# A change to a kernel

A Trainium2 kernel in raw Bass. Each change is traced through the code before it is run; then its result is given, and at the end why.

## The inputs

The reference program's inputs, by name, type and shape:

~~~text
x: float32 [6250, 256]
src: int32 [100000]
dst: int32 [100000]
L0_gnn_W1: float32 [256, 512]
L0_gnn_b1: float32 [512]
L0_gnn_W2: float32 [512, 256]
L0_gnn_b2: float32 [256]
L0_ffn_Wr: float32 [256, 8]
L0_ffn_br: float32 [8]
L0_ffn_W1: float32 [8, 256, 256]
L0_ffn_b1: float32 [8, 256]
L0_ffn_g1: float32 [8, 256]
L0_ffn_be1: float32 [8, 256]
L0_ffn_m1: float32 [8, 256]
L0_ffn_v1: float32 [8, 256]
L0_ffn_W2: float32 [8, 256, 256]
L0_ffn_b2: float32 [8, 256]
L0_ffn_g2: float32 [8, 256]
L0_ffn_be2: float32 [8, 256]
L0_ffn_m2: float32 [8, 256]
L0_ffn_v2: float32 [8, 256]
L0_ffn_Wo: float32 [8, 256, 256]
L0_ffn_bo: float32 [8, 256]
~~~

## The kernel

This version passes the check below. Parts that the changes do not touch are left out, as marked.

~~~python
from contextlib import ExitStack
import concourse.bass as bass
from concourse import mybir
F32 = mybir.dt.float32
F16 = mybir.dt.float16
I32 = mybir.dt.int32
ALU = mybir.AluOpType
ACT = mybir.ActivationFunctionType
AX = mybir.AxisListType
ENG = mybir.EngineType
P = 128
N = 6250
D = 256
# ... lines 14 to 18 left out
BINS = -(-N // P)
LAST = N - (BINS - 1) * P
NPAD = BINS * P
EP, EF = 125, 800
# ... lines 23 to 30 left out
NENT = BOUND
NPAIR = NENT // 2
HE = NENT // 2
# ... lines 34 to 45 left out
def entry_plan():
# ... lines 47 to 58 left out
    flat = [p for step in plan for place in step for p in place]
    order = iter(range(PRO_PAIRS, done))
    plan = [[[next(order) for _ in place] for place in step] for step in plan]
    assert nhalf(0) == 1 and done == NPAIR and len(flat) == NPAIR - PRO_PAIRS
# ... lines 63 to 71 left out
def bank_users(plan):
    users = [("E", p) for p in range(PRO_PAIRS)]
    for x, places in enumerate(plan + [[[]] * 5]):
        for at in range(5):
            if at == 2 and x:
                users.append(("L", x - 1, 0))
            if at == 4 and x and halves_of(x - 1) == 2:
                users.append(("L", x - 1, 1))
            users += [("E", p) for p in places[at]]
# ... lines 81 to 87 left out
WS = 64.0
BN_NAMES = ["b1", "g1", "be1", "m1", "v1", "b2", "g2", "be2", "m2", "v2"]
def build(nc, x, src, dst, gW1, gb1, gW2, gb2, Wr, br, bn, W1, W2, Wo, bo, out):
    xn_dram = nc.dram_tensor("xn_hilo", (NPAD, 2 * D), F16, kind="Internal").ap()
    x_dram = nc.dram_tensor("x_whole_bins", (NPAD, D), F32, kind="Internal").ap()
    with ExitStack() as ctx:
        def sb(name, shape, dt):
            return ctx.enter_context(nc.sbuf_tensor(name, shape, dt))
# ... lines 96 to 99 left out
        acc = sb("acc", [P, BINS, D], F32)
        accf = acc[:].rearrange("p b d -> p (b d)")
        wsp = [sb(f"wsplit{l}", [P, EX, KD, 2, D], F16) for l in range(3)]
        wrs = sb("wrs", [P, KD, 2, EX], F16)
        gbuf = sb("gbuf", [P, SLOTS, 2 * D], F16)
        onehot = sb("onehot", [P, SLOTS, P], F16)
# ... lines 106 to 115 left out
        b3 = sb("b3", [3, D], F16)
        b3r = sb("b3r", [3, 2], F32)
        ones3 = sb("ones3", [3, P], F16)
        bosb = sb("bosb", [3 * EX, D], F32)
        bo3 = sb("bo3", [3 * EX, D], F16)
# ... lines 121 to 123 left out
        ident = sb("ident", [P, P], F32)
        iota_row = sb("iota_row", [P, P], F16)
# ... lines 126 to 128 left out
        yT = sb("yT", [P, 2, 2, KD, GT * P], F16)
        zz = sb("zz", [P, 2, 2, GT * P], F32)
        h1 = sb("h1", [P, 2, 2, KD, GT * P], F16)
        h2 = sb("h2", [P, 2, 2, KD, GT * P], F16)
# ... lines 133 to 145 left out
        wh = sb("wh", [P, GT, EX], F16)
        w3 = sb("w3", [P, GT, 3 * EX], F32)
        wT = sb("wT", [3 * EX, GT * P], F16)
        lowrow = sb("lowrow", [3 * EX, 2], F32)
        bolow = sb("bolow", [3 * EX, D], F32)
        junk = sb("junk", [P, EF], F16)
# ... lines 152 to 157 left out
        xrs = sb("xrs", [P, BINS], F32)
        xnm = sb("xnm", [P, BINS], F32)
# ... lines 160 to 165 stand in the diff
        pcoli = sb("pcoli", [P, NBLK], I32)
        pcol = sb("pcol", [P, NBLK], F32)
# ... lines 168 to 175 left out
        bbc = sb("bbc", [BINS, P], F32)
# ... lines 177 to 180 left out
        wst = h2[:].rearrange("p q a k n -> p (q a k n)").bitcast(F32).rearrange(
            "p (s k n) -> p s k n", s=4, k=KD)
        nst = onehot[:].rearrange("p e n -> p (e n)")[:, 0:4 * 2 * D].rearrange("p (s d) -> p s d", s=4)
# ... lines 184 to 188 left out
        cbi = nst[:, 0, 0:2 * (BINS + 1)].bitcast(I32)
        cbf = nst[:, 1, 0:2 * (BINS + 1)].bitcast(F32)
# ... lines 191 to 193 left out
        Mm = gb32[:, 2 * NENT:3 * NENT]
        bk = hT[:].rearrange("p k n -> p (k n)")[:, 0:NENT]
# ... lines 196 to 198 left out
        srcs = yt32[:, 1024:1024 + NENT]
        h132 = h1[:].rearrange("p a b k n -> p (a b k n)").bitcast(F32)
# ... lines 201 to 206 stand in the diff
        b1b = yt32[:, 1024:1024 + KH * P].rearrange("p (c n) -> p c n", c=KH)
        PA = ps("PA", [P, 2, 512])
        PB = ps("PB", [P, 2, 512])
        PT = ps("PT", [P, 2, 512])
        PN = ps("PN", [P, 2, D])
        PL = ps("PL", [P, 2, D])
        SHARED = (PN, PL, PT[:, 1, :].rearrange("p (a d) -> p a d", a=2))
        PQ = PT[:, 0, :]
        PQk = PQ.rearrange("p (k n) -> p k n", k=KD)
# ... lines 216 to 222 stand in the diff
            "xt_in0", "xt_in1", "x2_ready", "hs_ready", "hT_done", "hT_sb", "lin_done", "sd_ready", "y_ready",
            "yT_done", "yhi_ready", "ylo_ready", "lg_done", "ex_ready", "w_ready", "wT_done", "wT_sb",
            "bo_done", "bo_added", "l1_done", "l2_done", "l3_done", "z1_ready", "z2_ready", "lo1_ready", "lo2_ready",
            "y3_added", "out0", "out1", "ord_ready", "mem0")}
        wst_in = [sem(f"wst_in{i}") for i in range(4)]
# ... lines 228 to 232 left out
        for st in range(EX * G):
            for h in range(halves_of(st)):
                third[st, h] = len(third) + 1
        def loads_upto(g):
# ... lines 237 to 242 stand in the diff
        block = ctx.enter_context(nc.Block())
        NW = 3 * EX + 1
        def piece(n):
            if n == 3 * EX:
                return Wr.rearrange("(k p) e -> p k e", p=P), EX, wrs[:, :, 0, :], wrs[:, :, 1, :]
            l, e = n // EX, n % EX
            w = (W1, W2, Wo)[l]
            return w[e].rearrange("(k p) n -> p k n", p=P), D, wsp[l][:, e, :, 0, :], wsp[l][:, e, :, 1, :]
        @block.sync
        def _(sp):
            sp.dma_start(edges[0:EP, 0, :], src.rearrange("(p n) -> p n", p=EP)).then_inc(s["edges_in"], 16)
            sp.dma_start(edges[0:EP, 1, :], dst.rearrange("(p n) -> p n", p=EP)).then_inc(s["edges_in"], 16)
            sp.wait_ge(s["mem0"], 1)
            for c in range(4):
                sp.dma_start(acc[:, 12 * c:12 * c + 12, :], x[12 * c * P:(12 * c + 12) * P, :].rearrange(
                    "(t p) d -> p t d", p=P)).then_inc(s["x_in"], 16)
            sp.dma_start(acc[0:LAST, BINS - 1, :], x[(BINS - 1) * P:N, :]).then_inc(s["x_in"], 16)
            sp.wait_ge(s["x_in"], 16 * 5)
            for c in range(4):
                sp.dma_start(x_dram[12 * c * P:(12 * c + 12) * P, :].rearrange("(t p) d -> p t d", p=P),
                             acc[:, 12 * c:12 * c + 12, :]).then_inc(s["x_stored"], 16)
            sp.dma_start(x_dram[(BINS - 1) * P:NPAD, :], acc[:, BINS - 1, :]).then_inc(s["x_stored"], 16)
            sp.dma_start(gw1, gW1.rearrange("(k p) n -> p k n", p=P)).then_inc(s["gnnw_in"], 16)
            sp.dma_start(gw2, gW2.rearrange("(k p) n -> p k n", p=P)).then_inc(s["gnnw_in"], 16)
            for j, a in enumerate(bn):
                sp.dma_start(prm[:, j, :], a.rearrange("e (k p) -> (e k) p", p=P)).then_inc(s["small_in"], 16)
            for i in range(3):
                sp.dma_start(bosb[i * EX:(i + 1) * EX, :], bo).then_inc(s["small_in"], 16)
            sp.dma_start(br1[:], br.rearrange("(a n) -> a n", a=1)).then_inc(s["small_in"], 16)
            sp.dma_start(b2r[:], gb2.rearrange("(a n) -> a n", a=1)).then_inc(s["small_in"], 16)
            with nc.allow_non_contiguous_dma(reason="512 biases, once"):
                sp.dma_start(b1c[:], gb1.rearrange("(c p) -> p c", p=P)).then_inc(s["small_in"], 16)
            def load_weights(pieces):
                for n in pieces:
                    w, width, _, _ = piece(n)
                    if n >= 4:
                        sp.wait_ge(s["whi_ready"], n - 3)
# ... lines 280 to 293 stand in the diff
                    skip_runtime_bounds_check_because=IN_RANGE)
                for i in range(GS[g]):
                    sp.dma_start(xt[:, g % 2, i, :], x_dram[bass.ds(b[i] * P, P), :]).then_inc(s[f"xt_in{g % 2}"], 16)
            def store(g):
                _, b = nc.values_load_multi_w_load_instructions(
                    ordi[0:1, FIRST[g]:FIRST[g + 1]], engines=[ENG.SP], min_val=0, max_val=BINS - 1,
                    skip_runtime_bounds_check_because=IN_RANGE)
                sp.wait_ge(s["y3_added"], all_thirds(EX * g + EX - 1))
                for i in range(GS[g]):
                    sp.dma_start(out[bass.ds(b[i] * P, P), :], xt[:, g % 2, i, :]).then_inc(s[f"out{g % 2}"], 16)
            load_x(0)
            load_x(1)
            for g in range(G):
                store(g)
                if g + 2 < G:
                    sp.wait_ge(s[f"out{g % 2}"], loads_upto(g))
                    load_x(g + 2)
            for g in (G - 2, G - 1):
                sp.wait_ge(s[f"out{g % 2}"], loads_upto(g))
        @block.gpsimd
        def _(pool):
            c = [0]
            def step(ins):
                c[0] += 1
                ins.then_inc(s["consts"], 1)
            pool.memset(acc[:, BINS - 1, :], 0.0).then_inc(s["mem0"], 1)
            step(pool.memset(ident[:], 0.0))
            step(pool.iota(pidx[:], pattern=[[0, 1]], base=0, channel_multiplier=1))
            step(pool.iota(iri[:], pattern=[[1, P]], base=0, channel_multiplier=0))
            step(pool.iota(pcoli[:], pattern=[[1, NBLK]], base=0, channel_multiplier=NBLK))
            step(pool.memset(ones[:], 1.0))
            step(pool.memset(epsln[:], EPS_LN))
            step(pool.memset(epsbn[:], EPS_BN))
            step(pool.memset(cnt[:], 0.0))
            step(pool.iota(cbi, pattern=[[P, BINS + 1]], base=0, channel_multiplier=0))
            step(pool.iota(iotk.bitcast(I32), pattern=[[1, NENT]], base=0, channel_multiplier=0))
            pool.wait_ge(s["consts"], 10)
            step(pool.affine_select(out=ident[:], in_=ident[:], compare_op=ALU.not_equal, fill=1.0, base=0,
                                    pattern=[[-1, P]], channel_multiplier=1))
            step(pool.tensor_copy(iota_row[:], iri[:]))
            step(pool.tensor_copy(pcol[:], pcoli[:]))
            step(pool.tensor_copy(bcol[:], pidx[:]))
            step(pool.tensor_copy(tk, iotk.bitcast(I32)))
# ... lines 337 to 342 stand in the diff
                split[0] += 1
                ins.then_inc(s["bo_split"], 1)
                pool.wait_ge(s["bo_split"], split[0])
            high, low = nst[0:3 * EX, 2, 0:D], bolow[:]
            pool.wait_ge(s["small_in"], 16 * 16)
            bias(pool.tensor_scalar(lowrow[:, 1:2], bcol[0:3 * EX, :], 2 * EX - 0.5, None, ALU.is_gt))
            bias(pool.tensor_scalar(lowrow[:, 0:1], lowrow[:, 1:2], -1.0, 1.0, ALU.mult, ALU.add))
            bias(pool.tensor_copy(high, bosb[:]))
            bias(pool.tensor_tensor(low, bosb[:], high, ALU.subtract))
            bias(pool.tensor_scalar(low, low, lowrow[:, 1:2], None, ALU.mult))
            bias(pool.tensor_scalar(bosb[:], high, lowrow[:, 0:1], None, ALU.mult))
            bias(pool.tensor_tensor(bo3[:], bosb[:], low, ALU.add))
            pool.memset(ones3[:], 1.0).then_inc(s["b3_const"], 1)
            for i in range(2):
# ... lines 357 to 381 stand in the diff
                    pool.wait_ge(s["ord_ready"], 1)
                if k >= SLOTS and k % 2 == 0:
                    pool.wait_ge(s["ent_done"], k // 2 - RING + 1)
                pool.indirect_dma_start(gbuf[:, k % SLOTS, :], None, xn_dram,
                                        bass.IndirectOffsetOnAxis(dsti[:, k:k + 1], 0)).then_inc(gat[k % SLOTS], 16)
# ... lines 387 to 393 stand in the diff
                nc.scalar.activation(junk[0:EP, :], srcf[0:EP, :], ACT.Sign, bias=cntb[0:EP, b:b + 1],
                                     accum_out=cnt[0:EP, b:b + 1]).then_inc(s["counted"], 1)
            act.wait_ge(s["small_in"], 16 * 16)
            for l in range(2):
                nc.scalar.activation(prw[:, l, 0, :], prm[:, 5 * l + 4, :], ACT.Sqrt,
                                     bias=epsbn[0:2 * EX, :]).then_inc(s["bn_sqrt"], 1)
            act.wait_ge(s["x_in"], 16 * 5)
            jk = junk[:, 0:D]
            for t in range(BINS):
# ... lines 403 to 406 left out
                nc.scalar.activation(jk, acc[:, t, :], ACT.Copy, accum_out=sums[:, t:t + 1]).then_inc(s["x_summed"], 1)
            def weights_high(pieces):
                for n in pieces:
                    _, width, hi, _ = piece(n)
                    act.wait_ge(wst_in[n % 4], 16 * (n // 4 + 1))
# ... lines 412 to 418 stand in the diff
                prep(nc.scalar.activation(b1b[:, c, :], ones[:], ACT.Copy, scale=b1c[:, c:c + 1]))
            act.wait_ge(s["prep_pe"], 1)
            prep(nc.scalar.activation(w1T.rearrange("p c n -> p (c n)"), PT[:].rearrange("p a n -> p (a n)"), ACT.Copy))
            act.wait_ge(s["prep_pe"], 2)
            prep(nc.scalar.activation(W12[:], PN[:], ACT.Copy))
            prep(nc.scalar.activation(brb[:], PL[:, 1, 0:EX], ACT.Copy))
            nc.scalar.activation(b12[:], PL[:, 0, :], ACT.Copy).then_inc(s["b12_ready"], 1)
            act.wait_ge(s["b12_ready"], 1)
            act.wait_ge(s["b3_const"], 3)
            def b3_high(values, i):
                nc.scalar.activation(b3[:], values, ACT.Copy).then_inc(s["b3_part"], 1)
                act.wait_ge(s["b3_part"], i + 1)
                nc.scalar.activation(b3m[:], b3[:], ACT.Copy, scale=b3r[:, i:i + 1]).then_inc(s["b3_high"], 1)
            b3_high(b12[0:3, :], 0)
            act.wait_ge(s["prep_pe"], 3)
            for l in range(2):
                prep(nc.scalar.activation(bns[:, l, :], PT[:, 0, 32 * l:32 * l + 16], ACT.Copy))
                prep(nc.scalar.activation(bnt[:, l, :], PT[:, 0, 32 * l + 16:32 * l + 32], ACT.Copy))
            act.wait_ge(s["nmean_ready"], 1)
            for t in range(BINS):
# ... lines 439 to 442 left out
                nc.scalar.activation(jk, acc[:, t, :], ACT.Square, bias=nmean[:, t:t + 1],
                                     accum_out=sqs[:, t:t + 1]).then_inc(s["x_squared"], 1)
            act.wait_ge(s["x_squared"], BINS)
            nc.scalar.activation(xsd[:], sqs[:], ACT.Sqrt, bias=epsln[:], scale=1.0 / D).then_inc(s["xsd_ready"], 1)
            act.wait_ge(s["b3_rest"], 1)
# ... lines 448 to 460 stand in the diff
            def rows(g):
                act.wait_ge(s["acc_done"], min(2 * pairs_for(g), NENT))
                _, b = nc.values_load_multi_w_load_instructions(
# ... lines 464 to 467 left out
                for i in range(GS[g]):
                    nc.scalar.activation(hs[:, i, :], accf[:, bass.ds(b[i] * D, D)], ACT.Copy).then_inc(s["hs_ready"], 1)
            def rows_T(g, half):
# ... lines 471 to 474 left out
                nc.scalar.activation(hT[:, :, 2 * half * P:2 * half * P + w], PQk[:, :, 0:w], ACT.Copy).then_inc(s["hT_sb"], 1)
            def deviation(g):
                act.wait_ge(s["var_ready"], g + 1)
                nc.scalar.activation(sd[:, 0:GS[g]], mv[:, 0:GS[g], 1], ACT.Sqrt, bias=epsln[:]).then_inc(s["sd_ready"], 1)
            def normalise(g):
                act.wait_ge(s["nmr_ready"], g + 1)
                act.wait_ge(s["hT_done"], halves_upto(g + 1, -1))
                for i in range(GS[g]):
                    nc.scalar.activation(hs[:, i, :], xt[:, g % 2, i, :], ACT.Identity, bias=nmr[:, i:i + 1],
                                         scale=rstd[:, i:i + 1]).then_inc(s["y_ready"], 1)
            def y_high(g, half):
                w = len(bins_of(g, half)) * P
                act.wait_ge(s["yT_done"], halves_upto(g, half))
                nc.scalar.activation(yT[:, g % 2, 0, :, 2 * half * P:2 * half * P + w], PQk[:, :, 0:w],
                                     ACT.Copy).then_inc(s["yhi_ready"], 1)
            def exps(g):
                act.wait_ge(s["max_ready"], g + 1)
                for i in range(GS[g]):
                    nc.scalar.activation(ew[:, i, :], lg[:, i, :], ACT.Exp, bias=nmx[:, i:i + 1],
                                         accum_out=es[:, i:i + 1]).then_inc(s["ex_ready"], 1)
            def weights_T(g):
                act.wait_ge(s["wT_done"], g + 1)
                nc.scalar.activation(wT[:, 0:GS[g] * P], PQ[0:3 * EX, 0:GS[g] * P], ACT.Copy).then_inc(s["wT_sb"], 1)
            def z1(x, h):
# ... lines 499 to 503 left out
                nc.scalar.activation(h1[:, e % 2, 0, h, 0:w], PA[:, h, 0:w], ACT.Relu, bias=sh, scale=sc)
                nc.scalar.activation(PA[:, h, 0:w], PA[:, h, 0:w], ACT.Relu, bias=sh,
                                     scale=sc).then_inc(s["z1_ready"], 1)
            def z2(x, h):
# ... lines 508 to 510 left out
                    act.wait_ge(s["l3_done"], all_thirds(x - 2))
                sc, sh = bns[:, 1, 2 * e + h:2 * e + h + 1], bnt[:, 1, 2 * e + h:2 * e + h + 1]
                nc.scalar.activation(h2[:, e % 2, 0, h, 0:w], PB[:, h, 0:w], ACT.Relu, bias=sh, scale=sc)
# ... lines 514 to 520 stand in the diff
            deviation(0)
            normalise(0)
            for half in range(nhalf(0)):
                y_high(0, half)
            act.wait_ge(s["wlo_ready"], NW)
# ... lines 526 to 557 left out
        def _(dve):
# ... lines 559 to 573 left out
            def batch_norm():
# ... lines 575 to 582 left out
                for l in range(2):
                    b_, g_, be_, m_ = [prm[:, 5 * l + i, :] for i in range(4)]
                    own(V.tensor_tensor(prw[:, l, 1, :], prw[:, l, 1, :], g_, ALU.mult), False)
                    own(V.tensor_tensor(prw[:, l, 0, :], b_, m_, ALU.subtract), l == 1)
                own(V.tensor_scalar(prw[:, :, 2, :], prw[:, :, 1, :], 1.0 / WS, None, ALU.mult), False)
                own(V.tensor_tensor(prw[:, :, 3, :], prw[:, :, 0, :], prw[:, :, 1, :], ALU.mult))
# ... lines 589 to 597 left out
            def halves(src_, dst_, width, m, mirror):
                a = src_[:, 0:width].rearrange("p (b m) -> p b m", m=m)
                o = dst_[:, 0:width].rearrange("p (b m) -> p b m", m=m)
# ... lines 601 to 609 left out
            def schedule():
                nS = [0]
                def st(ins, wait=True):
                    nS[0] += 1
                    ins.then_inc(s["sched_dve"], 1)
                    if wait:
                        dve.wait_ge(s["sched_dve"], nS[0])
                dve.wait_ge(s["sched_pe"], 1)
                st(V.tensor_scalar(smi[:, 0:2], PL[0:BINS, 0, 0:2], -0.5, E_EDGES / 2.0, ALU.mult, ALU.add))
                st(V.tensor_scalar(smi[:, 2:3], smi[:, 0:1], 7, None, ALU.logical_shift_right), False)
                st(V.tensor_scalar(sm[:, 0:1], smi[:, 1:2], 127.0, None, ALU.add))
                st(V.tensor_copy(smi[:, 3:4], sm[:, 0:1]))
                st(V.tensor_scalar(smi[:, 4:5], smi[:, 3:4], 7, None, ALU.logical_shift_right))
                st(V.tensor_copy(sm[:, 1:2], smi[:, 2:3]), False)
                st(V.tensor_copy(sm[:, 2:3], smi[:, 4:5]), False)
                st(V.memset(sm[:, 4:5], 1.0))
                st(V.tensor_tensor(sm[:, 3:4], sm[:, 2:3], sm[:, 1:2], ALU.subtract))
                st(V.scalar_tensor_tensor(out=sm[:, 5:6], in0=sm[:, 3:4], scalar=64.0, in1=bcol[0:BINS, :],
                                          op0=ALU.mult, op1=ALU.add))
                st(V.tensor_scalar(mb[:], ones[0:BINS, 0:BINS], sm[:, 5:6], None, ALU.mult))
                assert nS[0] == SCHED_B
                yield
                dve.wait_ge(s["sched_pe"], 2)
                st(V.tensor_scalar(Lm[:], PL[0:BINS, 0, 0:BINS], sm[:, 5:6], None, ALU.is_gt))
                yield
                dve.wait_ge(s["sched_pe"], 3)
                st(V.tensor_copy(sm[:, 6:8], PL[0:BINS, 1, 0:2]))
                st(V.tensor_tensor(sm[:, 8:9], sm[:, 6:7], sm[:, 3:4], ALU.add), False)
                st(V.tensor_tensor(sm[:, 9:10], sm[:, 1:2], sm[:, 6:7], ALU.subtract), False)
                st(V.tensor_scalar(Rm[:], iota_row[0:BINS, 0:BINS], sm[:, 7:8], None, ALU.is_equal), False)
                st(V.tensor_scalar(bbc[:], ones[0:BINS, :], bcol[0:BINS, :], None, ALU.mult))
                st(V.tensor_scalar(dbc[:], ones[0:BINS, :], sm[:, 9:10], None, ALU.mult), False)
                st(V.tensor_scalar(Mm[0:BINS, :], iotk[0:BINS, :], sm[:, 6:7], None, ALU.is_ge))
                st(V.scalar_tensor_tensor(out=Mm[0:BINS, :], in0=iotk[0:BINS, :], scalar=sm[:, 8:9],
                                          in1=Mm[0:BINS, :], op0=ALU.is_lt, op1=ALU.mult))
                assert nS[0] == SCHED_M
# ... lines 646 to 652 stand in the diff
                st(V.tensor_scalar(bofs[0:1, :, 0:EPC], bk[0:1, :].rearrange("p (c m) -> p c m", m=EPC), float(D),
                                   None, ALU.mult))
                assert nS[0] == SCHED_T
                yield
                dve.wait_ge(s["sched_pe"], 5)
                st(V.tensor_copy(ordi[0:1, 0:BINS], PN[0:1, 0, 0:BINS]))
                for blk in range(NBLK):
                    V.tensor_scalar(PmA[:, blk * SLOTS:(blk + 1) * SLOTS], tk[:, 0:SLOTS], pcol[:, blk:blk + 1], None,
                                    ALU.is_equal).then_inc(s["firsts"], 1)
                for blk in range(2):
                    V.tensor_scalar(Pm[blk % 2], tk[:, SLOTS:], pcol[:, blk:blk + 1], None,
# ... lines 664 to 670 stand in the diff
                V.tensor_scalar(gray[:, 2:3], pidx[:], 1, None, ALU.bitwise_and).then_inc(s["diag"], 1)
                dve.wait_ge(s["diag"], 3)
                for j in range(7):
# ... lines 674 to 676 left out
                V.tensor_scalar(sgn[:], gray[:, 2:10], -2.0, 1.0, ALU.mult, ALU.add).then_inc(s["diag"], 1)
                dve.wait_ge(s["diag"], 11)
                for j in range(7):
                    V.tensor_scalar(dsg[:, j, :], ident[:], sgn[:, 1 + j:2 + j], None, ALU.mult).then_inc(s["diag"], 1)
# ... lines 681 to 690 left out
            for level in range(1, 11):
                m = 1 << level
                width = -(-EF // m) * m
                if level == 6:
                    partition_signs()
                if level == 10:
                    V.tensor_scalar(keyf[1 - cur[0]], keyf[cur[0]], sgn[:, 0:1], None, ALU.mult).then_inc(s["sorted_step"], 1)
# ... lines 698 to 701 left out
                while d >= 2:
                    if level == 10 and d == 2:
                        last_step(keyf[cur[0]], keyf[1 - cur[0]], 2)
                    else:
                        halves(keyf[cur[0]], keyf[1 - cur[0]], width, d, d == m)
                    cur[0] = 1 - cur[0]
                    d //= 2
            pieces = schedule()
            for j in range(1, 8):
# ... lines 711 to 724 left out
                for d in range(j - 1, 0, -1):
                    if d == 1:
                        last_step(keyf[cur[0]], keyf[1 - cur[0]], 2)
# ... lines 728 to 733 stand in the diff
                if j in (5, 7):
                    next(pieces)
                o = keyf[1 - cur[0]]
                dve.wait_ge(s["turned"], 4 * (j - 1) + 3)
                V.tensor_copy(khalf[:], PB[:, 0, :]).then_inc(s["sorted_step"], 1)
# ... lines 739 to 741 left out
                compare(khalf[:], PB[:, 1, :], o[:, 0:512], o[:, 512:SW])
                cur[0] = 1 - cur[0]
                for d in range(9, 0, -1):
                    if d == 1 and j < 7:
                        last_step(keyf[cur[0]], keyf[1 - cur[0]], 2)
                    else:
                        halves(keyf[cur[0]], keyf[1 - cur[0]], SW, 1 << d, False)
# ... lines 749 to 755 stand in the diff
            def onehots(p):
                for k in (2 * p, 2 * p + 1):
# ... lines 758 to 769 left out
            dve.wait_ge(s["firsts"], NBLK + 3)
            V.tensor_copy(srcs[:, first_columns], srcs[:, first_columns].bitcast(I32)).then_inc(s["firsts"], 1)
# ... lines 772 to 779 stand in the diff
                                ALU.is_equal).then_inc(s["select"], 1)
                if blk == 3:
# ... lines 782 to 786 left out
            for i in range(2):
                V.tensor_copy(pat[:, SLOTS + i * RE:SLOTS + (i + 1) * RE], PT[:, i, 0:RE]).then_inc(s["select"], 1)
# ... lines 789 to 792 left out
            def other_rows():
# ... lines 794 to 798 left out
                V.scalar_tensor_tensor(out=srel[:, SLOTS:], in0=bk[:, SLOTS:], scalar=-float(P), in1=srcs[:, SLOTS:],
                                       op0=ALU.mult, op1=ALU.add).then_inc(s["select"], 1)
                dve.wait_ge(s["select"], NBLK + 6)
            regs = [None]
            def load_bins(c):
                _, regs[0] = nc.values_load_multi_w_load_instructions(
# ... lines 805 to 843 left out
            def shift(g):
# ... lines 845 to 847 left out
                V.scalar_tensor_tensor(out=nmr[:, 0:T], in0=mv[:, 0:T, 0], scalar=-1.0, in1=rstd[:, 0:T],
                                       op0=ALU.mult, op1=ALU.mult).then_inc(s["nmr_ready"], 1)
            def y_low(g, half):
# ... lines 851 to 853 left out
                V.tensor_tensor(yT[:, g % 2, 1, :, at_], PQk[:, :, 0:w], yT[:, g % 2, 0, :, at_],
                                ALU.subtract).then_inc(s["ylo_ready"], 1)
            def maxima(g):
                T = GS[g]
                dve.wait_ge(s["lg_done"], g + 1)
                for i in range(T):
                    own(V.scalar_tensor_tensor(out=lg[:, i, :], in0=PQ[:, i * EX:(i + 1) * EX], scalar=1.0 / WS,
                                               in1=brb[:], op0=ALU.mult, op1=ALU.add), i == T - 1)
                own(V.tensor_reduce(mx[:, 0:T], lg[:, 0:T, :], AX.X, ALU.max))
                V.tensor_scalar(nmx[:, 0:T], mx[:, 0:T], -1.0, None, ALU.mult).then_inc(s["max_ready"], 1)
            def router(g):
# ... lines 865 to 867 left out
                for i in range(T):
                    own(V.tensor_scalar(wn[:, i, :], ew[:, i, :], er[:, i:i + 1], None, ALU.mult), i == T - 1)
            def router_parts(g):
# ... lines 871 to 874 left out
                own(V.tensor_scalar(w64[:, g % 2, 0:T, :], wn[:, 0:T, :], 1.0 / WS, None, ALU.mult))
                own_at[g] = count[0]
                V.tensor_tensor(w3[:, 0:T, EX:2 * EX], wn[:, 0:T, :], wh[:, 0:T, :], ALU.subtract).then_inc(s["w_ready"], 1)
# ... lines 878 to 885 left out
            def lo1(x, h):
                e, w = x % EX, GS[x // EX] * P
                dve.wait_ge(s["z1_ready"], 2 * x + h + 1)
                V.tensor_tensor(h1[:, e % 2, 1, h, 0:w], PA[:, h, 0:w], h1[:, e % 2, 0, h, 0:w],
                                ALU.subtract).then_inc(s["lo1_ready"], 1)
            def lo2(x, h):
                e, w = x % EX, GS[x // EX] * P
                dve.wait_ge(s["z2_ready"], 2 * x + h + 1)
                V.tensor_tensor(h2[:, e % 2, 1, h, 0:w], PB[:, h, 0:w], h2[:, e % 2, 0, h, 0:w],
                                ALU.subtract).then_inc(s["lo2_ready"], 1)
            def weigh(x, half):
# ... lines 897 to 907 left out
                for i in range(2 * half, min(2 * half + 2, T)):
                    ins = V.scalar_tensor_tensor(out=xt[:, par, i, :], in0=bank(("L", x, half))[:, i % 2, :],
                                                 scalar=w64[:, par, i, e:e + 1],
                                                 in1=xt[:, par, i, :], op0=ALU.mult, op1=ALU.add)
                ins.then_inc(s["y3_added"], 1)
            def weights_low(pieces):
                for n in pieces:
                    _, width, hi, lo = piece(n)
                    dve.wait_ge(s["whi_ready"], n + 1)
                    dve.wait_ge(s["wlo_ready"], n)
                    V.tensor_tensor(lo, wst[:, n % 4, :, 0:width], hi, ALU.subtract).then_inc(s["wlo_ready"], 1)
            for p in range(PRO_PAIRS):
                weights_low(range(W_FIRST + 2 * max(p - 2, 0), min(W_FIRST + 2 * max(p - 1, 0), NW)))
# ... lines 921 to 988 left out
        def _(pe):
            T_ = nc.tensor
# ... lines 991 to 997 stand in the diff
                                            gw1[:, k, c * P:(c + 1) * P], ident[:])
                last.then_inc(s["prep_pe"], 1)
                pe.wait_ge(s["prep_act"], KH + 1)
                for m in range(KD):
                    for c in range(KH):
                        T_.matmul(PN[:, m, :], w1T[:, c, m * P:(m + 1) * P], gw2[:, c, :], start=c == 0, stop=c == KH - 1)
                pe.wait_ge(s["small_in"], 16 * 16)
                for c in range(KH):
                    T_.matmul(PL[:, 0, :], b1b[:, c, :], gw2[:, c, :], start=c == 0, stop=False)
                T_.matmul(PL[:, 0, :], ones[0:1, :], b2r[:], start=False, stop=True)
                T_.matmul(PL[:, 1, 0:EX], ones[0:1, :], br1[:], start=True, stop=True).then_inc(s["prep_pe"], 1)
                pe.wait_ge(s["prep_dve"], 2)
                for l in range(2):
                    for q in range(2):
                        last = T_.transpose(PT[:, 0, (2 * l + q) * 16:(2 * l + q) * 16 + 16], prw[:, l, 2 + q, :],
                                            ident[0:2 * EX, 0:2 * EX])
                last.then_inc(s["prep_pe"], 1)
            upto = [0]
            def at(n):
                upto[0] = n
                return n
            def warm(bank):
                n = turn_at[sum(t <= upto[0] for t in turn_at)]
                if n - upto[0] < WARM_GAP:
                    return
# ... lines 1023 to 1029 stand in the diff
                warm(pa)
                for hf in range(2):
                    pe.wait_ge(s["sorted_step"], at(next(turn)))
                    for b in range(4 * hf, 4 * hf + 4):
                        last = T_.matmul(pa[:, b * P:(b + 1) * P], keyf[cur][:, b * P:(b + 1) * P], dsg[:, j - 1, :],
                                         start=True, stop=True)
                    last.then_inc(s["turned"], 1)
                if j == 5:
                    pe.wait_ge(s["sched_dve"], SCHED_B)
                    T_.matmul(PL[0:BINS, 0, 0:BINS], mb[:], ident[0:BINS, 0:BINS], start=True,
                              stop=True).then_inc(s["sched_pe"], 1)
                if j == 6:
# ... lines 1042 to 1062 stand in the diff
                    pe.wait_ge(s["counted"], BINS + 1)
                    T_.matmul(PL[0:BINS, 0, 0:1], cnt[:, 0:BINS], ones[:, 0:1], start=True, stop=True)
                    T_.matmul(PL[0:BINS, 0, 1:2], cnt[:, 1:BINS + 1], ones[:, 0:1], start=True,
                              stop=True).then_inc(s["sched_pe"], 1)
# ... lines 1067 to 1072 stand in the diff
            for blk in range(NBLK):
# ... lines 1074 to 1079 stand in the diff
                    last = T_.matmul(PT[:, i, 0:RE], keyf[SORTED_IN][:, blk * P:(blk + 1) * P],
                                     Pm[blk % 2][:, i * RE:(i + 1) * RE], start=blk == 0, stop=blk == NBLK - 1)
                last.then_inc(s["sched_pe"], 1)
# ... lines 1083 to 1091 left out
            def entries(p):
# ... lines 1093 to 1097 left out
                for i in range(2):
# ... lines 1099 to 1101 left out
                    T_.matmul(to[:, i, :], onehot[:, m, :], gbuf[:, m, 0:D], start=True, stop=False)
                    last = T_.matmul(to[:, i, :], onehot[:, m, :], gbuf[:, m, D:2 * D], start=False, stop=True)
                last.then_inc(s["ent_done"], 1)
            def rows_T(g, half):
# ... lines 1106 to 1110 left out
                for i in bins_of(g, half):
                    for k in range(KD):
                        last = T_.transpose(PQk[:, k, i % 2 * P:(i % 2 + 1) * P], hs[:, i, k * P:(k + 1) * P], ident[:])
                last.then_inc(s["hT_done"], 1)
            def linear(g, half):
# ... lines 1116 to 1118 left out
                for i in bins_of(g, half):
                    for k in range(KD):
                        T_.matmul(PQ[:, (i % 2) * D:(i % 2) * D + D], hT[:, k, i * P:(i + 1) * P],
                                  W12[:, k, :], start=k == 0, stop=False)
                    last = T_.matmul(PQ[:, (i % 2) * D:(i % 2) * D + D], ones3[:], b3[:],
                                     start=False, stop=True)
                last.then_inc(s["lin_done"], 1)
            def y_T(g, half):
# ... lines 1127 to 1130 left out
                for i in bins_of(g, half):
                    for k in range(KD):
                        last = T_.transpose(PQk[:, k, i % 2 * P:(i % 2 + 1) * P], hs[:, i, k * P:(k + 1) * P], ident[:])
                last.then_inc(s["yT_done"], 1)
            def logits(g):
                pe.wait_ge(s["yhi_ready"], halves_upto(g + 1, -1))
                pe.wait_ge(s["ylo_ready"], halves_upto(g + 1, -1))
                for i in range(GS[g]):
                    n = 0
                    for k in range(KD):
                        for wp, yp in PASSES:
                            last = T_.matmul(PQ[:, i * EX:(i + 1) * EX], yT[:, g % 2, yp, k, i * P:(i + 1) * P],
# ... lines 1143 to 1145 left out
            def weights_T(g):
                pe.wait_ge(s["w_ready"], g * 3 + 3)
                for i in range(GS[g]):
                    last = T_.transpose(PQ[0:3 * EX, i * P:(i + 1) * P], w3[:, i, :], ident[:])
                last.then_inc(s["wT_done"], 1)
            def biases(g, half):
# ... lines 1152 to 1154 left out
                for i in bins_of(g, half):
                    last = T_.matmul(PQ[:, (i % 2) * D:(i % 2) * D + D], wT[:, i * P:(i + 1) * P], bo3[:],
                                     start=True, stop=True)
                last.then_inc(s["bo_done"], 1)
            def L1(x, h):
# ... lines 1160 to 1164 left out
                for k in range(KD):
                    for wp, yp in PASSES:
                        last = T_.matmul(PA[:, h, 0:w], wsp[0][:, e, k, wp, h * P:(h + 1) * P],
# ... lines 1168 to 1170 left out
            def L2(x, h):
# ... lines 1172 to 1179 left out
                for k in range(KD):
                    for wp, yp in PASSES:
                        last = T_.matmul(PB[:, h, 0:w], wsp[1][:, e, k, wp, h * P:(h + 1) * P],
# ... lines 1183 to 1185 left out
            def L3(x, half):
# ... lines 1187 to 1193 left out
                for i in range(2 * half, min(2 * half + 2, GS[g])):
                    n = 0
                    for k in range(KD):
                        for wp, yp in PASSES:
                            last = T_.matmul(to[:, i % 2, :], h2[:, e % 2, yp, k, i * P:(i + 1) * P],
# ... lines 1199 to 1210 left out
            pe.wait_ge(s["wlo_ready"], NW)
# ... lines 1212 to 1260 left out
IN_RANGE = ("a bin is a sum of at most BINS - 1 ones of the schedule's masks, or the place of the one in a row "
# ... lines 1262 to 1265 left out
PLACES = {0: (), 1: (2,), 2: (0, 3), 3: (0, 2, 4), 4: (0, 1, 2, 4), 5: (0, 1, 2, 3, 4)}
SCHED_B = 11
# ... lines 1268 to 1273 stand in the diff
LOCAL_CUR = 56 % 2
SORTED_IN = (56 + 28 + 70) % 2
# ... lines 1276 to 1293 left out
~~~

## The check

Each version is built for the chip and then run in the instruction-level simulator with its race detector on. The run must end, and the outputs must be finite and agree with the reference within bounds. A version can fail by a data race, a semaphore race, a deadlock, NaN or inf, wrong values, a read of memory that it has not written, or a refusal by the build. The simulator fills memory that was never written with NaN and refuses most reads of bytes that still belong to an earlier tile.

## Change 1, to the kernel above

~~~diff
--- before.py
+++ after.py
@@ -160,6 +160,8 @@
         epsln = sb("epsln", [P, 1], F32)
         epsbn = sb("epsbn", [P, 1], F32)
         ones = sb("ones", [P, P], F32)
+        nid = sb("nid", [P, P], F16)
+        wid = sb("wid", [P, P], F32)
         pidx = sb("pidx", [P, 1], I32)
         gray = sb("gray", [P, 10], I32)
         sgn = sb("sgn", [P, 8], F32)
@@ -201,6 +203,7 @@
         Pm = [h132[:, i * NENT:i * NENT + 2 * RE] for i in range(2)]
         PmA = junk[:].bitcast(F32)[:, 0:NBLK * SLOTS]
         xt32 = xt[:].rearrange("p a t d -> p (a t d)")
+        nsx = xt32.bitcast(F16).rearrange("p (s d) -> p s d", s=8)
         gw1 = xt32[:, 0:KD * HID].rearrange("p (k n) -> p k n", k=KD)
         gw2 = xt32[:, 1024:1024 + KH * D].rearrange("p (k n) -> p k n", k=KH)
         w1T = hT[:].rearrange("p k n -> p (k n)").rearrange("p (c n) -> p c n", c=KH)
@@ -216,7 +219,7 @@
         s = {n: sem(n) for n in (
             "edges_in", "x_in", "gnnw_in", "small_in", "consts", "keys", "sorted_step", "turned", "diag",
             "srcf_ready", "counted", "x_summed", "nmean_ready", "x_squared", "var_ready", "xsd_ready", "xrs_ready",
-            "xnm_ready", "x_stored", "xn_ready", "xnhi_ready", "xnlo_ready", "nst_stored0", "nst_stored1",
+            "xnm_ready", "x_stored", "xn_ready", "xnhi_ready", "xnd_done", "wd_done", "xnlo_ready", "nst_stored0", "nst_stored1",
             "nst_stored2", "nst_stored3", "whi_ready", "wlo_ready",
             "prep_pe", "prep_dve", "prep_act", "firsts", "first_ready", "prep_own", "bn_sqrt", "sched_dve", "sched_pe", "b12_ready", "b3_const", "b3_part", "b3_high", "b3_rest",
             "oh_ready", "select", "own", "nmr_ready", "max_ready", "bo_split", "ent_done", "acc_done",
@@ -237,6 +240,10 @@
             return 16 * sum(GS[i] for i in range(g % 2, g + 1, 2))
         def all_thirds(x):
             return third[x, halves_of(x) - 1]
+        def rest(n):
+            return PT[:, n % 2, :].rearrange("p (a d) -> p a d", a=2)
+        def twos(n):
+            return range(2 * n, min(2 * n + 2, BINS))
         def bank(user):
             return SHARED[place_of[user] % len(SHARED)]
         turn_at = []
@@ -280,14 +287,18 @@
                         sp.wait_ge(s["wlo_ready"], n - 3)
                     sp.dma_start(wst[:, n % 4, :, 0:width], w).then_inc(wst_in[n % 4], 16)
             load_weights(range(W_FIRST + 4))
-            for t in range(BINS):
-                sp.wait_ge(s["xnhi_ready"], t + 1)
-                sp.wait_ge(s["xnlo_ready"], t + 1)
-                sp.dma_start(xn_dram[t * P:(t + 1) * P, :], nst[:, t % 4, :]).then_inc(s[f"nst_stored{t % 4}"], 16)
+            for n in range(TWOS):
+                w = len(twos(n))
+                sp.wait_ge(s["xnhi_ready"], n + 1)
+                sp.wait_ge(s["xnlo_ready"], n + 1)
+                sp.dma_start(xn_dram[2 * n * P:(2 * n + w) * P, :].rearrange("(t p) d -> p t d", p=P),
+                             nsx[:, 2 * (n % 4):2 * (n % 4) + w, :]).then_inc(s[f"nst_stored{n % 4}"], 16)
             load_weights(range(W_FIRST + 4, NW))
             sp.wait_ge(s["x_stored"], 16 * 5)
             sp.wait_ge(s["ord_ready"], 1)
             sp.wait_ge(s["prep_pe"], 3)
+            for i in range(4):
+                sp.wait_ge(s[f"nst_stored{i}"], 16 * ((TWOS - 1 - i) // 4 + 1))
             def load_x(g):
                 _, b = nc.values_load_multi_w_load_instructions(
                     ordi[0:1, FIRST[g]:FIRST[g + 1]], engines=[ENG.SP], min_val=0, max_val=BINS - 1,
@@ -337,6 +348,8 @@
             step(pool.tensor_copy(cbf, cbi))
             pool.wait_ge(s["consts"], 16)
             step(pool.tensor_copy(iotk, tk))
+            step(pool.tensor_scalar(nid[:], ident[:], -1.0, None, ALU.mult))
+            step(pool.tensor_scalar(wid[:], ident[:], WS, None, ALU.mult))
             step(pool.tensor_scalar(cntb[:], cbf, -1.0, 0.5, ALU.mult, ALU.add))
             split = [0]
             def bias(ins):
@@ -357,25 +370,15 @@
                 pool.tensor_scalar(b3r[:, i:i + 1], bcol[0:3, :], i + 0.5, None, ALU.is_gt).then_inc(s["b3_const"], 1)
             pool.wait_ge(s["x_summed"], BINS)
             pool.tensor_scalar(nmean[:], sums[:], -1.0 / D, None, ALU.mult).then_inc(s["nmean_ready"], 1)
-            def weights_low(pieces):
-                for n in pieces:
-                    _, width, hi, lo = piece(n)
-                    pool.wait_ge(s["whi_ready"], n + 1)
-                    pool.tensor_tensor(lo, wst[:, n % 4, :, 0:width], hi, ALU.subtract).then_inc(s["wlo_ready"], 1)
-            weights_low(range(W_FIRST))
             pool.wait_ge(s["b3_high"], 1)
             pool.tensor_tensor(b3w[:], b12[0:3, :], b3m[:], ALU.subtract).then_inc(s["b3_rest"], 1)
             pool.wait_ge(s["xrs_ready"], 1)
             pool.wait_ge(s["nmean_ready"], 1)
             pool.tensor_tensor(xnm[:], nmean[:], xrs[:], ALU.mult).then_inc(s["xnm_ready"], 1)
-            for t in range(BINS):
-                pool.wait_ge(s["xnhi_ready"], t + 1)
-                pool.tensor_tensor(nst[:, t % 4, D:2 * D], acc[:, t, :], nst[:, t % 4, 0:D],
-                                   ALU.subtract).then_inc(s["xnlo_ready"], 1)
             pool.wait_ge(s["b3_high"], 2)
             pool.tensor_tensor(b3w[:], b3w[:], b3m[:], ALU.subtract).then_inc(s["b3_rest"], 1)
             for i in range(4):
-                pool.wait_ge(s[f"nst_stored{i}"], 16 * ((BINS - 1 - i) // 4 + 1))
+                pool.wait_ge(s[f"nst_stored{i}"], 16 * ((TWOS - 1 - i) // 4 + 1))
             pool.wait_ge(s["first_ready"], 1)
             for k in range(NENT):
                 if k == TK_SLOT or k == SLOTS:
@@ -387,7 +390,7 @@
         @block.scalar
         def _(act):
             act.wait_ge(s["srcf_ready"], 1)
-            act.wait_ge(s["consts"], 18)
+            act.wait_ge(s["consts"], 20)
             for b in range(BINS + 1):
                 if b:
                     act.wait_ge(s["counted"], b)
@@ -412,7 +415,17 @@
                     part = wst[:, n % 4, :, 0:width]
                     nc.scalar.activation(hi, part, ACT.Copy, scale=WS)
                     nc.scalar.activation(part, part, ACT.Copy, scale=WS).then_inc(s["whi_ready"], 1)
-            weights_high(range(W_FIRST))
+            def first_low(n):
+                _, _, _, lo = piece(n)
+                act.wait_ge(s["wd_done"], n + 1)
+                nc.scalar.activation(lo, rest(n), ACT.Copy).then_inc(s["wlo_ready"], 1)
+            for n in range(W_FIRST):
+                _, width, hi, _ = piece(n)
+                act.wait_ge(wst_in[n % 4], 16 * (n // 4 + 1))
+                nc.scalar.activation(hi, wst[:, n % 4, :, 0:width], ACT.Copy, scale=WS).then_inc(s["whi_ready"], 1)
+                if n:
+                    first_low(n - 1)
+            first_low(W_FIRST - 1)
             def prep(ins):
                 ins.then_inc(s["prep_act"], 1)
             for c in range(KH):
@@ -448,13 +461,25 @@
             b3_high(b3w[:], 1)
             act.wait_ge(s["xnm_ready"], 1)
             act.wait_ge(s["x_stored"], 16 * 5)
-            for t in range(BINS):
-                nc.scalar.activation(acc[:, t, :], acc[:, t, :], ACT.Identity, bias=xnm[:, t:t + 1],
-                                     scale=xrs[:, t:t + 1]).then_inc(s["xn_ready"], 1)
-                if t >= 4:
-                    act.wait_ge(s[f"nst_stored{t % 4}"], 16 * (t // 4))
-                act.wait_ge(s["xn_ready"], t + 1)
-                nc.scalar.activation(nst[:, t % 4, 0:D], acc[:, t, :], ACT.Copy).then_inc(s["xnhi_ready"], 1)
+            def xn_low(n):
+                act.wait_ge(s["xnd_done"], n + 1)
+                w = len(twos(n))
+                nc.scalar.activation(nsx[:, 2 * (n % 4):2 * (n % 4) + w, D:2 * D], rest(n)[:, 0:w, :],
+                                     ACT.Copy).then_inc(s["xnlo_ready"], 1)
+            for n in range(TWOS):
+                for t in twos(n):
+                    nc.scalar.activation(acc[:, t, :], acc[:, t, :], ACT.Identity, bias=xnm[:, t:t + 1],
+                                         scale=xrs[:, t:t + 1]).then_inc(s["xn_ready"], 1)
+                if n >= 4:
+                    act.wait_ge(s[f"nst_stored{n % 4}"], 16 * (n // 4))
+                act.wait_ge(s["xn_ready"], twos(n)[-1] + 1)
+                w = len(twos(n))
+                nc.scalar.activation(nsx[:, 2 * (n % 4):2 * (n % 4) + w, 0:D], acc[:, 2 * n:2 * n + w, :],
+                                     ACT.Copy).then_inc(s["xnhi_ready"], 1)
+                if n >= 2:
+                    xn_low(n - 2)
+            for n in (TWOS - 2, TWOS - 1):
+                xn_low(n)
             act.wait_ge(s["b3_rest"], 2)
             nc.scalar.activation(b3[:], b3w[:], ACT.Copy).then_inc(s["b3_part"], 1)
             weights_high(range(W_FIRST, NW))
@@ -514,7 +539,6 @@
                 nc.scalar.activation(PB[:, h, 0:w], PB[:, h, 0:w], ACT.Relu, bias=sh,
                                      scale=sc).then_inc(s["z2_ready"], 1)
             act.wait_ge(s["ord_ready"], 1)
-            act.wait_ge(s["xnlo_ready"], BINS)
             rows(0)
             for half in range(nhalf(0)):
                 rows_T(0, half)
@@ -646,7 +670,7 @@
                 yield
                 dve.wait_ge(s["sched_pe"], 4)
                 for i in range(2):
-                    st(V.tensor_copy(bk[:, i * HE:(i + 1) * HE], PT[:, i, 0:HE]), False)
+                    st(V.tensor_copy(bk[:, i * HE:(i + 1) * HE], PB[:, i, 0:HE]), False)
                     st(V.tensor_tensor(tk[:, i * HE:(i + 1) * HE], iotk[:, i * HE:(i + 1) * HE],
                                        (PN, PL)[i][:].rearrange("p a d -> p (a d)")[:, 0:HE], ALU.add), False)
                 dve.wait_ge(s["sched_dve"], nS[0])
@@ -664,7 +688,7 @@
                                     ALU.is_equal).then_inc(s["select"], 1)
                 yield
             def partition_signs():
-                dve.wait_ge(s["consts"], 18)
+                dve.wait_ge(s["consts"], 20)
                 V.tensor_scalar(gray[:, 0:1], pidx[:], 1, None, ALU.logical_shift_right).then_inc(s["diag"], 1)
                 dve.wait_ge(s["diag"], 1)
                 V.tensor_tensor(gray[:, 1:2], gray[:, 0:1], pidx[:], ALU.bitwise_xor).then_inc(s["diag"], 1)
@@ -728,6 +752,8 @@
                     else:
                         halves(keyf[cur[0]], keyf[1 - cur[0]], SW, 1 << d, False)
                     cur[0] = 1 - cur[0]
+                    if j == 6 and d == 2:
+                        next(pieces)
                 if j == 4:
                     dve.wait_ge(s["xsd_ready"], 1)
                     V.reciprocal(xrs[:], xsd[:]).then_inc(s["xrs_ready"], 1)
@@ -749,7 +775,7 @@
                     cur[0] = 1 - cur[0]
                 if j == 1:
                     batch_norm()
-                if 4 <= j < 7:
+                if 4 <= j < 6:
                     next(pieces)
             turn_at.append(cnt_[0])
             assert cur[0] == SORTED_IN
@@ -772,8 +798,6 @@
             dve.wait_ge(s["firsts"], NBLK + 4)
             V.scalar_tensor_tensor(out=srel[:, first_columns], in0=bk[:, first_columns], scalar=-float(P),
                                    in1=srcs[:, first_columns], op0=ALU.mult, op1=ALU.add).then_inc(s["firsts"], 1)
-            for i in range(4):
-                dve.wait_ge(s[f"nst_stored{i}"], 16 * ((BINS - 1 - i) // 4 + 1))
             for blk in range(2, NBLK):
                 dve.wait_ge(s["sched_pe"], 6 + blk - 1)
                 V.tensor_scalar(Pm[blk % 2], tk[:, SLOTS:], pcol[:, blk:blk + 1], None,
@@ -991,7 +1015,7 @@
             pa, pb = [x_[:].rearrange("p a n -> p (a n)") for x_ in (PA, PB)]
             def prep():
                 pe.wait_ge(s["gnnw_in"], 32)
-                pe.wait_ge(s["consts"], 18)
+                pe.wait_ge(s["consts"], 20)
                 for k in range(KD):
                     for c in range(KH):
                         last = T_.transpose(PT[:, c // 2, (c % 2) * D + k * P:(c % 2) * D + k * P + P],
@@ -1023,7 +1047,25 @@
                 pe.wait_ge(s["sorted_step"], at(n - WARM_GAP + 2))
                 for _ in range(WARM_N):
                     T_.matmul(bank[:, 0:P], ident[:], ones[:], start=True, stop=True)
+            def rows_rest(pairs):
+                for n in pairs:
+                    pe.wait_ge(s["xnhi_ready"], n + 1)
+                    if n >= 2:
+                        pe.wait_ge(s["xnlo_ready"], n - 1)
+                    w = len(twos(n))
+                    T_.matmul(rest(n)[:, 0:w, :], ident[:], acc[:, 2 * n:2 * n + w, :], start=True, stop=False)
+                    T_.matmul(rest(n)[:, 0:w, :], nid[:], nsx[:, 2 * (n % 4):2 * (n % 4) + w, 0:D], start=False,
+                              stop=True).then_inc(s["xnd_done"], 1)
+            def weights_rest(pieces):
+                for n in pieces:
+                    _, width, hi, _ = piece(n)
+                    pe.wait_ge(s["whi_ready"], n + 1)
+                    if n >= 2:
+                        pe.wait_ge(s["wlo_ready"], n - 1)
+                    T_.matmul(rest(n), wid[:], wst[:, n % 4, :, 0:width], start=True, stop=False)
+                    T_.matmul(rest(n), nid[:], hi, start=False, stop=True).then_inc(s["wd_done"], 1)
             pe.wait_ge(s["diag"], 18)
+            pe.wait_ge(s["consts"], 20)
             turn = iter(turn_at)
             cur = LOCAL_CUR
             for j in range(1, 8):
@@ -1042,21 +1084,27 @@
                     pe.wait_ge(s["prep_act"], KH + 7)
                     pe.wait_ge(s["sched_dve"], SCHED_M)
                     for i in range(2):
-                        T_.matmul(PT[:, i, 0:HE], bbc[:], Mm[0:BINS, i * HE:(i + 1) * HE], start=True, stop=True)
+                        T_.matmul(PB[:, i, 0:HE], bbc[:], Mm[0:BINS, i * HE:(i + 1) * HE], start=True, stop=True)
                         last = T_.matmul((PN, PL)[i][:].rearrange("p a d -> p (a d)")[:, 0:HE], dbc[:],
                                          Mm[0:BINS, i * HE:(i + 1) * HE], start=True, stop=True)
                     last.then_inc(s["sched_pe"], 1)
                 if j == 7:
                     pe.wait_ge(s["sched_dve"], SCHED_T)
                     T_.matmul(PN[:, 0, 0:BINS], bbc[:], Rm[:], start=True, stop=True).then_inc(s["sched_pe"], 1)
+                weights_rest(W_AT.get((j, "A"), ()))
+                rows_rest(XN_AT.get((j, "A"), ()))
                 cur = (cur + j) % 2
                 warm(pb)
+                if j == 6:
+                    pe.wait_ge(s["sched_dve"], SCHED_T - 1)
                 for hf in range(2):
                     pe.wait_ge(s["sorted_step"], at(next(turn)))
                     for b in range(4 * hf, 4 * hf + 4):
                         last = T_.transpose(pb[:, b * P:(b + 1) * P], keyf[cur][:, b * P:(b + 1) * P], ident[:])
                     last.then_inc(s["turned"], 1)
+                weights_rest(W_AT.get((j, "B"), ()))
                 if j == 2:
+                    pe.wait_ge(s["wlo_ready"], W_FIRST)
                     prep()
                 if j == 4:
                     pe.wait_ge(s["b12_ready"], 1)
@@ -1067,6 +1115,7 @@
                 if j == 5:
                     pe.wait_ge(s["sched_dve"], SCHED_B + 1)
                     T_.matmul(PL[0:BINS, 1, 0:2], Lm[:], sm[:, 3:5], start=True, stop=True).then_inc(s["sched_pe"], 1)
+                rows_rest(XN_AT.get((j, "B"), ()))
             pe.wait_ge(s["firsts"], NBLK)
             warm(pb)
             pe.wait_ge(s["sorted_step"], next(turn))
@@ -1074,6 +1123,7 @@
                 last = T_.matmul(PL[:, 1, 0:SLOTS], keyf[SORTED_IN][:, blk * P:(blk + 1) * P],
                                  PmA[:, blk * SLOTS:(blk + 1) * SLOTS], start=blk == 0, stop=blk == NBLK - 1)
             last.then_inc(s["sched_pe"], 1)
+            pe.wait_ge(s["xnlo_ready"], TWOS)
             for blk in range(NBLK):
                 pe.wait_ge(s["select"], blk + 1)
                 for i in range(2):
@@ -1268,6 +1318,16 @@
 SCHED_M = SCHED_B + 9
 SCHED_T = SCHED_M + 5
 W_FIRST = 12
+TWOS = (BINS + 1) // 2
+def shares(table):
+    at, first = {}, 0
+    for level, turn, n in table:
+        at[level, turn] = range(first, first + n)
+        first += n
+    return at, first
+W_AT, w_all = shares([(1, "B", 7), (2, "A", 5)])
+XN_AT, xn_all = shares([(4, "B", 4), (5, "A", 3), (5, "B", 5), (6, "A", 3), (6, "B", 5), (7, "A", 4), (7, "B", 1)])
+assert w_all == W_FIRST and xn_all == TWOS
 WARM_GAP = 10
 WARM_N = 10
 PASSES = [(0, 0), (0, 1), (1, 0)]
~~~

### Trace

1. The diff, hunk by hunk.
 - New tiles `nid` (F16) and `wid` (F32), 768 bytes per partition.
 - `nsx`: `xt` viewed as 8 slots of 512 F16.
 - Semaphores `xnd_done`, `wd_done`.
 - Helpers `rest(n)` (bank `PT[:, n % 2]`) and `twos(n)`.
 - SP stores two bins at a time from `nsx`, and waits on `nst_stored0..3` before `load_x`.
 - Pool builds `nid`, `wid`; its `weights_low` and `xnlo` loops go; `consts` ends at 20.
 - ACT makes `lo` and `xnlo` from PSUM; `rows(0)` loses its `xnlo_ready` wait.
 - The schedule's `bk` source moves from `PT` to `PB`; its fourth piece moves into level 6, after `d == 2`.
 - DVE loses its `nst_stored` waits.
 - PE gains `rows_rest`, `weights_rest`, a `SCHED_T - 1` wait at `j == 6`, and `xnlo_ready` waits.
 - Tables `W_AT`, `XN_AT`.

2. Constants. `consts` steps: 10, then affine_select 11, `iota_row` 12, `pcol` 13, `bcol` 14, `tk` 15, `cbf` 16, `iotk` 17, `nid` 18, `wid` 19, `cntb` 20. `nid` and `wid` read `ident` after the wait for 16. PE waits for 20 before level 1, so both operands are written. The count agrees with every changed wait.

3. Does `nsx` overwrite live bytes? The slices of `gw1` and `gw2` split `xt` at 1024 floats; 8 x 512 F16 fills 2048 floats. ACT writes `nsx` after waiting for `prep_pe` 3, and PE's reads of `gw1` and `gw2` precede that increment. At the other end, `load_x` now waits for all stores. With BINS = 49 and TWOS = 25 the counts are 7, 6, 6, 6, which sum to 25. Each store followed `xnlo_ready`, which followed PE's read in `xnd_done`. Closed at both ends.

4. Weight remainders. For n = 0, PE waits `whi_ready` 1 and writes `PT[:, 0]`: `wid` times raw `wst`, minus `hi`, 512 fp32 in one bank, dtypes paired F32/F32 and F16/F16. n = 2 waits `wlo_ready` 1, so ACT has read bank 0. n = 11 waits `wlo_ready` 10. ACT's trip n issues `hi` of n, then waits `wd_done` n for the piece before; PE needs that earlier `hi` and at most low parts that ACT issues in earlier trips, so no cycle. SP reloads slot n % 4 at `wlo_ready` n - 3, after PE's read. Twelve pieces are 7 + 5, and `prep` waits `wlo_ready` 12 before reusing `PT`. DVE's later pieces start from 12. Sound.

5. Row remainders. 4+3+5+3+5+4+1 = 25. n = 0: two bins scaled into `acc`, wait `xn_ready` 2, hi halves into slots 0 and 1. n = 4 waits `nst_stored0` 16; n = 24 waits 96, has w = 1, bin 48, slot 0. ACT issues hi(n), then lo(n - 2); PE's n waits `xnhi_ready` n + 1 and `xnlo_ready` n - 1. Store n - 4 depends on lo(n - 4), issued in trip n - 2. The tail issues lo 23 and 24. No cycle.

6. Can PE stall the sort that ACT needs? ACT needs `xnm_ready`, hence `xrs_ready`, which DVE raises in level 4 before it waits for `turned` 4*(j-1)+3. `rows_rest` first runs after level 4's transposes. ACT's `bns` and `bnt` reads of `PT` precede `xnhi_ready` 1, and the Trainium skill gives ScalarE a strict FIFO queue. Closed.

7. Does a removed wait expose anything? DVE's `nst_stored` waits guarded `onehot`, which the stores no longer use. Pool's bias work in `nst` slot 2 precedes `nmean_ready`, hence `xsd_ready`, which DVE waits for. `acc` updates follow `ent_done`, and PE passes `xnlo_ready` 25 before entries. `rows(0)` waits for `acc_done`, so the same chain stands in for the lost ACT wait. Pool still waits on the 25 stores before gathers.

8. Schedule piece order: level 4 end, level 5 middle, level 5 end, level 6 after `d == 2`, level 7 middle. The fourth waits for `sched_pe` 4, issued in level 6's first half; its count of five to `SCHED_T` stands. At the time of the `PB` matmuls, `SCHED_M` proves DVE has finished level 5's `PB` reads.

9. What else writes `PB` before `bk` is copied? PE order at `j == 6`: matmuls into `PB[:, i, 0:HE]`, `sched_pe` 4, `rows_rest`, `warm(pb)`, and only then `pe.wait_ge(s["sched_dve"], SCHED_T - 1)`. `warm` writes `bank[:, 0:P]`, which is `PB[:, 0, 0:128]`, the first 128 columns of the `bk` source. The new wait guards the transposes but follows `warm`. Does `warm` fire here, and is its own wait late enough?

10. It returns if `n - upto < WARM_GAP`, with WARM_GAP 10. `upto` is level 6's second first-half turn, `n` the next turn. DVE runs, for each of two halves, a `khalf` copy and a compare from PSUM, then `d` = 5, 4, 3, 2, then the first half of `last_step`. The increments inside `compare` and `halves` are left out. A compare-exchange needs a minimum and a maximum; if each raises `sorted_step`, the gap is 6 + 8 + 2 = 16, and `warm` fires. At one increment per step the gap is 4 + 4 + 1 = 9 and it returns. The printed style (`st`, `own`, the `khalf` copy) increments on each instruction.

11. If it fires, `warm` waits for `sorted_step` >= n - 8, reached around `d` = 5 or 4. The `bk` copy comes after `d == 2`, around n - 2. DVE's copy waits only for `sched_pe` 4, raised before `warm`. Nothing orders PE's ten writes against DVE's read of the same bank and columns. The Trainium skill calls simultaneous access of two engines to one bank and quadrant a collision; the overwritten columns would also hold the ones of `ident` times `ones`.

12. Weighing. Weight and row splits, slot reuse, counts and the removed waits close on printed lines. The exposed place is `warm(pb)` in level 6 between producer and reader of `PB`, with the guard one line too late. It depends on left-out increments, but the likely count makes it fire. The forecast is an unordered PSUM access, ahead of any wrong value.

Verdict before the run: it fails with a data race (chance of passing: 37 in 100).

### Result

The version failed with a data race.

~~~text
PsumBankConflict: PSUM bank conflict (core 0): DVE READ(PB) and the earlier PE WRITE(PB) both use PSUM bank 2, partitions 0-31, and nothing orders them: the earlier instruction is PE instruction #273 and engine DVE is only synchronized with PE instructions through #260.
Prior Instruction I-19125 :  PE Matmult out=[dt.float32@PB_set:[[1024, 128], [1, 128]]] in=[dt.float32@ones_set:[[128, 128], [1, 128]], dt.float32@ident_set:[[128, 128], [1, 128]]] start_tensor_calc=True stop_tensor_calc=True tile_size=(128, 128) tile_position=(0, 0) 
Current Instruction I-8018 : DVE TensorCopy wait:S[sched_pe]>=4 out=[dt.float32@hT_set:[[1024, 128], [1, 415]]] in=[dt.float32@PB_set:[[1024, 128], [1, 415]]]  update:S[sched_dve]++1
~~~

## Trying a fix

Steps 9 to 11 found it: PE #273, with `ident` and `ones` as inputs, is a matmul of level 6's `warm(pb)`, and DVE's 415-column copy to `bk` is ordered only through #260 by `sched_pe` 4. The `SCHED_T - 1` wait must come before `warm(pb)`.

~~~diff
--- before.py
+++ after.py
@@ -1095,7 +1095,7 @@
                 rows_rest(XN_AT.get((j, "A"), ()))
                 cur = (cur + j) % 2
-                warm(pb)
                 if j == 6:
                     pe.wait_ge(s["sched_dve"], SCHED_T - 1)
+                warm(pb)
                 for hf in range(2):
                     pe.wait_ge(s["sorted_step"], at(next(turn)))
~~~

The fourth piece raises five increments after `SCHED_M`, the first four of them on the `bk` and `tk` steps, so `SCHED_T - 1` covers both `bk` copies and both reads of `PN` and `PL` before `warm` writes `PB`. DVE needs only `sched_pe` 4 there, raised earlier on PE, so the moved wait closes no cycle. Semaphore totals and space are unchanged. What remains is a second fault behind the first, most likely in left-out aliases of `tk` or `onehot`; a pass is likely. Chance of passing: 77 in 100.

The patched version passed the check.

The pass confirms, in the simulator, that the pair is ordered; the patched version was not run on a chip. The patch cures the fault with the wait already there, keeps every part of the change and gives up only the earlier start of level 6's `warm(pb)`, whose matmuls now come after the `bk` and `tk` steps. The forecast's risk in aliases of `tk` or `onehot` was a guess at left-out lines. The printed lines show no second place to mend.

## Why change 1 failed

A producer's semaphore orders its reader after it, but not the producer engine's later writes to that bank; those that share the reader's quadrant must themselves be ordered against the reader, here after it, by PE's wait on `sched_dve`. The rule comes from the message, and the Trainium skill's page "PSUM — Partial Sum Buffer" agrees. Before the change the copy read `PT`, which this `warm` never touches.

A run on a chip would likely go wrong if the two overlap: the same page gives error 1004 and wrong data. Even without overlap, a late copy would read columns holding `ident` times `ones`, that is ones. Not run on a chip.

The trace in hindsight. The forecast was right, by the real cause; steps 9 and 11 decided it and hold. Step 10 rested on left-out lines, the increments inside `compare` and `halves`, and inferred two per compare-exchange from style. The message settles that `warm` fired; the exact gap stays unprinted. Step 11's place of release, "around `d` = 5 or 4", rests on the same inference. The recounts hold: 20 `consts` steps, 7, 6, 6, 6 stores summing to 25, 12 weight pieces, 25 row groups, the last with one bin. The patched version's pass agrees, in the simulator, with the closings of steps 3 to 8.

To carry over. When a result moves to another PSUM bank, list every write to the reader's quadrants of that bank, on any engine, and every read of them by an engine other than the reader's, that comes after the producer and could run before the reader is done, dummy warm-up matmuls included. Check that each is ordered against the reader, and after it where it overwrites the result: where the producing engine waits for the reader, that the guarding wait stands before the first of them.
